# A change to a kernel

A Trainium2 kernel in raw Bass. Each change is traced through the code before it is run; then its result is given, and at the end why.

## The inputs

From the reference program:

~~~python
kernel_name = 'mk_metaformer_d2_conv_nchw2048_r4_c9b098'
~~~

The reference program's inputs, by name, type and shape:

~~~text
x: float32 [16, 512, 16, 12]
L0_conv_A: float32 [512, 512]
L0_conv_W1_t: float32 [8192, 10]
L0_conv_W2_t: float32 [10, 8192]
L0_conv_W1_c: float32 [6144, 10]
L0_conv_W2_c: float32 [10, 6144]
L0_conv_W1_s: float32 [192, 10]
L0_conv_W2_s: float32 [10, 192]
L0_conv_W_gcn: float32 [16, 16]
L0_conv_tcn_w: float32 [16, 16, 1, 3]
L0_conv_tcn_b: float32 [16]
L0_conv_res_w: float32 [16, 16, 1, 1]
L0_conv_res_b: float32 [16]
L0_conv_ln_g: float32 [16]
L0_conv_ln_b: float32 [16]
L0_ffn_Wr: float32 [8, 512]
L0_ffn_Wg: float32 [8, 352, 512]
L0_ffn_Wu: float32 [8, 352, 512]
L0_ffn_Wd: float32 [8, 512, 352]
L1_conv_A: float32 [512, 512]
L1_conv_W1_t: float32 [8192, 10]
L1_conv_W2_t: float32 [10, 8192]
L1_conv_W1_c: float32 [6144, 10]
L1_conv_W2_c: float32 [10, 6144]
L1_conv_W1_s: float32 [192, 10]
L1_conv_W2_s: float32 [10, 192]
L1_conv_W_gcn: float32 [16, 16]
L1_conv_tcn_w: float32 [16, 16, 1, 3]
L1_conv_tcn_b: float32 [16]
L1_conv_res_w: float32 [16, 16, 1, 1]
L1_conv_res_b: float32 [16]
L1_conv_ln_g: float32 [16]
L1_conv_ln_b: float32 [16]
L1_ffn_w_up: float32 [1024, 512]
L1_ffn_w_down: float32 [512, 1024]
~~~

## The kernel

This version passes the check below. Parts that the changes do not touch are left out, as marked.

~~~python
from contextlib import ExitStack
import numpy as np
import concourse.bass as bass
from concourse import mybir
F32 = mybir.dt.float32
F32R = mybir.dt.float32r
BF16 = mybir.dt.bfloat16
I32 = mybir.dt.int32
U32 = mybir.dt.uint32
ALU = mybir.AluOpType
ACT = mybir.ActivationFunctionType
AX = mybir.AxisListType.X
B, N, C, T = 16, 512, 16, 12
CT = C * T
# ... lines 15 to 20 left out
P = 128
NK = N // P
HALF = CT // 2
TH = T // 2
TILES = B * 2
HB = B // 2
E = 8
INNER = 352
TOKENS = B * CT
CAP = int(1.25 * (TOKENS * 2 / E))
SLOTS = E * CAP
ST = 120
EST = CAP // ST
ST_TILES = E * EST
SN = 480
IK = [(0, 128), (128, 128), (256, 96)]
# ... lines 37 to 60 left out
class Semaphores:
    def __init__(self, nc):
        self.nc, self.live, self.ctx = nc, [], ExitStack()
    def __call__(self, phase, names):
        out = []
        for n in names.split():
            base, _, count = n.partition("*")
            made = [self.ctx.enter_context(self.nc.semaphore(f"{phase}_{base}_{i}")) for i in range(int(count or 1))]
# ... lines 69 to 72 left out
        self.old, self.retired, self.live, self.ctx = self.live, self.ctx, [], ExitStack()
# ... lines 74 to 78 left out
class Constants:
    def __init__(self, nc, s, d, gate_rows):
        self.nc, self.s = nc, s
        (self.ident_in, self.loaded) = s.sems("consts", "ident_in loaded")
        self.pairs = [
# ... lines 84 to 86 left out
            (s.wr[:, :, :], d["Wr"].rearrange("(k p) e -> p k e", p=P)),
# ... lines 88 to 101 left out
    def fill(self):
        self.nc.vector.memset(self.s.mhalf[:, :], -0.5)
        self.nc.vector.memset(self.s.c15[:, :, :], 1.5)
        self.nc.vector.memset(self.s.ones[:, :], 1.0)
def conv_loads(eng, s, d, L, loaded):
    p = lambda n: d[f"L{L}_conv_{n}"]
    wgT, tw, rwT, bias2 = staged(s)
    loads = [
# ... lines 110 to 113 left out
        (s.lng[:, :], p("ln_g").to_broadcast([P, O])),
        (s.lnb[:, :], p("ln_b").to_broadcast([P, O])),
# ... lines 116 to 128 left out
class ConvWeights:
    AT = 2 * CT
    BATCH = 9
    def __init__(self, nc, s, L, loaded):
        self.nc, self.s, self.loaded = nc, s, loaded
        (self.prep_done, self.replicas_done, self.mix_done, self.mix_taken) = s.sems(
# ... lines 135 to 138 left out
    def prepare(self, dve):
        nc, s = self.nc, self.s
        wgT, tw, rwT, bias2 = staged(s)
        self.step = Chain(dve, self.prep_done)
        dve.wait_ge(self.loaded, 16 * CONV_LOADS)
        nc.vector.tensor_scalar(s.wm[:, :, 0:KR], s.wm[:, :, 0:KR], 1.0 / float(np.sqrt(np.float32(CT))), None, ALU.mult)
        nc.vector.tensor_copy(self.lhs_g.rearrange("p (t c) -> p t c", t=T),
                              wgT.unsqueeze(1).to_broadcast([C, T, C])).then_inc(self.replicas_done, 1)
        nc.vector.tensor_copy(self.lhs_i.rearrange("p (t c) -> p t c", t=T),
                              s.ident[0:C, 0:C].unsqueeze(1).to_broadcast([C, T, C])).then_inc(self.replicas_done, 1)
        self.step(nc.vector.tensor_tensor(bias2[:, 0:O], bias2[:, 0:O], bias2[:, O:2 * O], ALU.add))
        nc.vector.tensor_copy(
            s.res[HALF:HALF + 1, :, :].rearrange("p h (t o) -> p (h t) o", o=O),
            bias2[:, 0:O].unsqueeze(1).to_broadcast([1, T, O]))
    def tensor(self, pe, ps):
        nc = self.nc
        _, tw, rwT, _ = staged(self.s)
# ... lines 156 to 168 left out
    def mix(self, h, dt):
        nc, s, step = self.nc, self.s, self.step
        rows = lambda x, n: x.unsqueeze(1).to_broadcast([HALF, n, O])
        mask = s.tmask[:, h, dt, :].unsqueeze(2).to_broadcast([HALF, T, O])
# ... lines 173 to 177 left out
        else:
            step(nc.vector.tensor_tensor(tm, tap, mask, ALU.mult))
            step(nc.vector.tensor_tensor(mix, mix, tm, ALU.add))
# ... lines 181 to 187 left out
def own_time(s, n):
    return s.tmask[:, 0, 1, 0:TH].unsqueeze(2).to_broadcast([HALF, TH, n])
def turns(eng, turn):
    turn(-2, 0, -1, second=False, third=False)
    turn(-1, 1, -1, third=False)
    with eng.Fori(0, B // 2 - 1) as i:
        turn(i * 2, 0, i)
        turn(i * 2 + 1, 1, i)
    turn(B - 2, 0, B // 2 - 1, first=False)
    turn(B - 1, 1, B // 2 - 1, first=False, second=False)
def keep_awake(nc, s, out, n):
    for _ in range(n):
        nc.tensor.matmul(out, s.ident[:, :], s.ident[:, :], start=True, stop=True)
STAT_STEPS = 4
def node_stats(nc, s, step, q, eps):
    even, odd = s.bst[0:HALF, :, 1:3], s.bst[0:HALF, :, 4:6]
    nc.vector.tensor_tensor(s.mv[0:HALF, q, :, :], even, odd, ALU.add)
    step(nc.vector.tensor_tensor(s.dm[0:HALF, :], s.bst[0:HALF, :, 1], s.bst[0:HALF, :, 4], ALU.subtract))
    step(nc.vector.scalar_tensor_tensor(out=s.dm[0:HALF, :], in0=s.dm[0:HALF, :], scalar=0.25,
                                        in1=s.dm[0:HALF, :], op0=ALU.mult, op1=ALU.mult))
    step(nc.vector.scalar_tensor_tensor(out=s.dm[0:HALF, :], in0=s.mv[0:HALF, q, :, 1], scalar=1.0 / N,
                                        in1=s.dm[0:HALF, :], op0=ALU.mult, op1=ALU.add))
    return nc.vector.tensor_scalar(s.vt[0:HALF, q, :], s.dm[0:HALF, :], eps, None, ALU.add)
def minus_mean(nc, s, dve, rstd_done, shift_done, b, q):
    dve.wait_ge(rstd_done, ready(b))
    nc.vector.scalar_tensor_tensor(out=s.nm[0:HALF, q, :], in0=s.mv[0:HALF, q, :, 0], scalar=-0.5,
                                   in1=s.rs[0:HALF, q, :], op0=ALU.mult, op1=ALU.mult).then_inc(shift_done, 1)
def since(eng, sem, n):
    if n > 0:
        eng.wait_ge(sem, n)
def stats_of(nc, s, step, rows, q, eps):
    nc.vector.bn_stats(s.bst[0:HALF, 0, :], rows[0])
    step(nc.vector.bn_stats(s.bst[0:HALF, 1, :], rows[1]))
    nc.vector.bn_aggr(s.mv[0:HALF, q, 0, :], s.bst[0:HALF, 0, :])
    step(nc.vector.bn_aggr(s.mv[0:HALF, q, 1, :], s.bst[0:HALF, 1, :]))
    return nc.vector.tensor_scalar(s.vt[0:HALF, q, :], s.mv[0:HALF, q, :, 1], eps, None, ALU.add)
def root(nc, s, q):
    return nc.gpsimd.tensor_tensor(s.rs[0:HALF, q, :], s.vt[0:HALF, q, :], s.mhalf[0:HALF, :], ALU.pow)
def shift(nc, s, q):
    return nc.vector.scalar_tensor_tensor(out=s.nm[0:HALF, q, :], in0=s.mv[0:HALF, q, :, 0], scalar=-1.0,
                                          in1=s.rs[0:HALF, q, :], op0=ALU.mult, op1=ALU.mult)
def halves_of(*tensors):
    return [t[0:HALF, h, :] for t in tensors for h in range(2)]
def pairs(flat):
# ... lines 232 to 257 stand in the diff
                load(0)
                load(1)
                if consts:
                    consts.rest(sp)
                load(2)
                load(3)
                for b in range(B):
                    if prefetch and b == 4:
                        prefetch(sp)
                    sp.wait_ge(xn_done, b + 1)
                    for h in range(2):
                        sp.dma_start(xn_rows[b][:, h, :], xn[b % 4][h]).then_inc(sent[b % 4], 16)
                    if b + 4 < B:
                        load(b + 4)
                for z in range(4):
                    sp.wait_ge(sent[z], B // 4 * 32)
                if consts:
                    consts.landed(sp)
            @block.tensor
            def _(pe):
                if consts:
                    consts.identity(pe)
                def turn_slab(b):
                    pe.wait_ge(xa_in[b % 4], (b // 4 + 1) * 16)
                    since(pe, xn_done, b - D + 1)
                    if route:
                        since(pe, raw_done, b - D + 1)
                    for h in range(2):
                        for k in range(NK):
                            last = nc.tensor.transpose(psx[b % D][0:HALF, h, P * k:P * k + P],
# ... lines 288 to 300 stand in the diff
                    for k in range(NK):
                        for h in range(2):
                            c0 = CT * (k % 2) + HALF * h
# ... lines 304 to 309 stand in the diff
                    if tail and b == tail.BATCH:
                        since(pe, nodes_sb, b)
# ... lines 312 to 326 stand in the diff
                            turn_slab(b + D)
                        if b == B - 2:
                            since(pe, xn_done, B - 1)
# ... lines 330 to 357 stand in the diff
                        statistics(b)
                    if tail and b == tail.BATCH:
                        consts.landed(dve)
                        tail.prepare(dve)
                    if tail and b == tail.BATCH + 2:
                        tail.take(dve, psa)
# ... lines 364 to 377 stand in the diff
            def _(act):
                def keep_raw(b):
                    act.wait_ge(var_done, b + 1)
                    since(act, kept[b % 3], b // 3 * 32)
                    for h in range(2):
                        last = nc.scalar.activation(raw[b % 3][h], psx[b % D][0:HALF, h, :], ACT.Copy)
# ... lines 384 to 394 stand in the diff
                    nc.scalar.activation(
                        s.shared[:, b * (NK * CT):(b + 1) * (NK * CT)].rearrange("p (a x) -> p a x", a=2),
                        psa[:, :, 0:2 * CT], ACT.Copy).then_inc(nodes_sb, 1)
                def send_raw(b):
                    act.wait_ge(raw_done, b + 1)
                    for h in range(2):
                        act.dma_start(keep[b][:, h, :], raw[b % 3][h]).then_inc(kept[b % 3], 16)
                for b in range(B + 1):
                    if route and b < B:
                        keep_raw(b)
                    if b < B:
                        apply_norm(b)
                    if route and b < B:
                        send_raw(b)
                    if not route and b > 0:
                        copy_nodes(b - 1)
                for z in range(3) if route else ():
                    act.wait_ge(kept[z], len(range(z, B, 3)) * 32)
def small_attention(nc, s, tag, chan, clear=False, ternary=None):
    W, X = (C, T) if chan else (T, C)
    n_all, n_half = B * W, HB * W
    w = s.wc if chan else s.wt
    scale = 1.0 / float(np.sqrt(np.float32(N * X)))
    xa = s.shared[:, 0:B * NK * CT].rearrange("p (b k x w) -> p b k x w", b=B, k=NK, w=W)
    mask = s.maskc if chan else s.maskt
    with ExitStack() as ctx:
        (proj_done, proj_sb, chosen, uv_done, score_done, chain_done, expd, probs, turned, turned_sb, folded) = s.sems(
            tag,
            "proj_done proj_sb chosen uv_done score_done chain_done expd probs turned turned_sb folded")
        psp = ctx.enter_context(nc.psum_tensor(f"{tag}_psp", [P, 512], F32))
        pss = [ctx.enter_context(nc.psum_tensor(f"{tag}_pss{g}", [P, 512], F32)) for g in range(2)]
        pst = [ctx.enter_context(nc.psum_tensor(f"{tag}_pst{g}", [P, 512], F32)) for g in range(2)]
        psf = [ctx.enter_context(nc.psum_tensor(f"{tag}_psf{g}", [P, 512], F32)) for g in range(2)]
        part = s.z0[:, :, :].rearrange("p k x -> p (k x)")[:, 0:n_all]
        fold = (lambda h: s.foldc[:, :]) if chan else (lambda h: s.foldt[0:n_half, h, :])
        halves = range(1) if chan else range(2)
        with nc.Block() as block:
            @block.sync
            def _(sp):
                if ternary:
                    ternary.loads(sp)
                if clear:
                    s.sems.clear_retired(sp)
            @block.tensor
            def _(pe):
                for x in range(X):
                    for k in range(NK):
                        last = nc.tensor.matmul(psp[PROJ * k:PROJ * k + PROJ, 0:n_all], w[:, k, x, :],
                                                xa[:, :, k, x, :],
# ... lines 444 to 468 left out
            def _(act):
# ... lines 470 to 473 left out
                for g in range(2):
                    act.wait_ge(chain_done, 2 * g + 2)
                    nc.scalar.activation(s.sp[0:n_half, g, 0:n_half], s.st[0:n_half, g, 0:n_half], ACT.Exp,
                                         bias=s.sm[0:n_half, g:g + 1],
                                         accum_out=s.sl[0:n_half, g:g + 1]).then_inc(expd, 1)
            @block.vector
            def _(dve):
# ... lines 481 to 483 left out
                for g in range(2):
                    dve.wait_ge(score_done, g + 1)
                    step(nc.vector.scalar_tensor_tensor(out=s.st[0:n_half, g, 0:n_half], in0=pss[g][0:n_half, 0:n_half],
                                                        scalar=scale, in1=mask[0:n_half, 0:n_half],
                                                        op0=ALU.mult, op1=ALU.add))
# ... lines 489 to 508 left out
def mix_channels(nc, s, tag, xn_rows, d, L, ternary=None):
    with ExitStack() as ctx:
        (xn_in, big_done, mixed, out_done, late) = s.sems(
# ... lines 512 to 514 left out
        psm = [ctx.enter_context(nc.psum_tensor(f"{tag}_ps{q}", [P, 2, 512], F32)) for q in range(2)]
        psq = ctx.enter_context(nc.psum_tensor(f"{tag}_psq", [P, 512], F32)) if ternary else None
        with nc.Block() as block:
# ... lines 518 to 530 left out
            def _(dve):
                dve.sem_inc(big_done, LEAD)
                def big_matrix(b):
                    if b >= 2:
                        dve.wait_ge(mixed, ready(b - 2))
                    for h in range(2):
                        last = nc.vector.tensor_tensor(
                            big[b % 2][0:HALF, h, :].rearrange("p (c t) -> p c t", t=T),
                            s.rct[0:HALF, b * C:b * C + C].unsqueeze(2).to_broadcast([HALF, C, T]),
                            s.tmask[:, h, 1, :].unsqueeze(1).to_broadcast([HALF, C, T]), ALU.mult)
# ... lines 541 to 593 left out
def graph_conv(nc, s, tag, xn_rows, x_in, x_out, prefetch=None):
    with ExitStack() as ctx:
        (xn_in, xr_in, sent, kron_done, kw_done, kw_sb, uv_done, uv_high, uv_sb, z_done, z_sb,
         score_done, nmax_done, expd, probs, probs_turned, probs_turned_sb, y_done, relu_done, stats_done,
         recip_done, sq_done,
         guess_done, newton_done, rstd_done, scaled, out_done, base_done, gained) = s.sems(
# ... lines 600 to 603 left out
            "guess_done newton_done rstd_done scaled out_done base_done gained")
        xnT, xr, kron, kw = [s.xnT0, s.xnT1], [s.xr0, s.xr1], [s.k0, s.k1], [s.kw0, s.kw1]
        u, v, z, y, dv, sq = [s.u0, s.u1], [s.v0, s.v1], [s.z0, s.z1], [s.y0, s.y1], [s.d0, s.d1], s.sqr
        e, pr, pt = [s.e0, s.e1], [s.p0, s.p1], [s.pt0, s.pt1]
        pss = [ctx.enter_context(nc.psum_tensor(f"{tag}_s{j}", [P, 512], F32)) for j in range(2)]
        pst = [ctx.enter_context(nc.psum_tensor(f"{tag}_t{j}", [P, 512], F32)) for j in range(2)]
        psz = ctx.enter_context(nc.psum_tensor(f"{tag}_z", [P, 2, 512], F32))
        psy = ctx.enter_context(nc.psum_tensor(f"{tag}_y", [P, 2, 512], F32))
# ... lines 612 to 614 left out
        lanes = lambda t: flat(t).unsqueeze(2).to_broadcast([P, NK * T, O])
        gain = lambda t: t[:, :].unsqueeze(1).to_broadcast([P, T, O])
        with nc.Block() as block:
# ... lines 618 to 663 left out
            def _(pe):
                for sem in (kw_done, uv_done, z_done, score_done, probs_turned, y_done):
                    pe.sem_inc(sem, LEAD)
                keep_awake(nc, s, psy[:, 0, 0:P], 4)
# ... lines 668 to 720 left out
                def turn(b, q, i, softmax=True, project=True, norm=True, kron=True, total=True):
# ... lines 722 to 727 left out
                    if project and not softmax:
                        keep_awake(nc, s, psy[:, 0, 0:P], 3)
# ... lines 730 to 735 left out
                    if project and not softmax:
                        keep_awake(nc, s, psy[:, 0, 0:P], 12)
# ... lines 738 to 752 left out
            def _(dve):
# ... lines 754 to 771 left out
                def kron_matrix(b, q):
                    dve.wait_ge(kw_done, free(b, 2))
                    for h in range(2):
                        last = nc.vector.tensor_tensor(
                            kron[q][0:HALF, h, :].rearrange("p (t c) -> p t c", t=T),
                            s.rc[0:HALF, bass.ds(b * C, C)].unsqueeze(1).to_broadcast([HALF, T, C]),
                            s.rt[0:HALF, h, bass.ds(b * T, T)].unsqueeze(2).to_broadcast([HALF, T, C]), ALU.mult)
                    last.then_inc(kron_done, 1)
                def split_uv(b, q):
                    dve.wait_ge(uv_high, ready(b))
                    dve.wait_ge(score_done, (b - 2) * NK + NK + LEAD)
                    for out, high, c, rows in ((u[q], s.uh, 0, psz[0:KR, 1, :]),
                                               (v[q], s.vh, 1, psz[VROW:NPROJ, 1, :])):
                        last = nc.vector.scalar_tensor_tensor(out=out[0:KR, :], in0=high[0:KR, :],
                                                              scalar=s.lowmask[0:KR, c:c + 1], in1=rows,
                                                              op0=ALU.mult, op1=ALU.add)
                    last.then_inc(uv_sb, 1)
                def centre(b, q):
                    step.begin(b * NORM_STEPS)
                    dve.wait_ge(relu_done, ready(b))
                    step(nc.vector.tensor_reduce(flat(s.mu), oct_(y[q]), AX, ALU.add))
# ... lines 793 to 795 left out
                def variance(b, q):
# ... lines 797 to 799 left out
                    step(nc.vector.tensor_reduce(flat(s.var), oct_(sq), AX, ALU.add))
                    step(nc.vector.tensor_scalar(s.var[:, :, :], s.var[:, :, :], 1.0 / O, 1e-5, ALU.mult, ALU.add))
# ... lines 802 to 804 left out
                    nc.vector.tensor_scalar(s.rstd[:, :, :].bitcast(I32), s.guess[:, :, :], -1.0,
                                            float(0x5F3759DF), ALU.mult, ALU.add).then_inc(guess_done, 1)
                    assert step.k == NORM_STEPS
                def divide(b, q):
                    dve.wait_ge(rstd_done, ready(b))
                    nc.vector.tensor_tensor(oct_(dv[q]), oct_(dv[q]), lanes(s.rstd),
                                            ALU.mult).then_inc(scaled, 1)
                def residual(b, q, i):
# ... lines 813 to 815 left out
                    nc.vector.tensor_tensor(y[q][:, :, :], dv[q][:, :, :], xr[q][:, :, :], ALU.add).then_inc(out_done, 1)
# ... lines 817 to 846 left out
            def _(pool):
                pool.sem_inc(base_done, LEAD)
                pool.sem_inc(gained, LEAD)
                pool.sem_inc(rstd_done, LEAD)
                chain = Chain(pool, newton_done)
                with pool.Fori(0, B // 2) as i:
                    for q in range(2):
                        b = i * 2 + q
                        pool.wait_ge(xr_in[q], dma_ready(i))
                        for k in range(NK):
                            v_ = xr[q][:, k, :].rearrange("p (t o) -> p t o", o=O)
                            last = nc.gpsimd.tensor_tensor(v_, v_, gain(s.lnb), ALU.add)
# ... lines 859 to 869 left out
                        last.then_inc(rstd_done, 1)
# ... lines 871 to 876 left out
            def _(act):
# ... lines 878 to 894 left out
                def row_exp(b, k):
# ... lines 896 to 898 left out
                    nc.scalar.activation(e[k % 2][:, :], pss[k % 2][:, :], ACT.Exp,
                                         bias=s.nm2[:, k % 2:k % 2 + 1],
# ... lines 901 to 941 left out
def expert_weights(sp, s, d, e):
    sp.dma_start(s.gu[:, :, 0:INNER], d["Wg"][e].rearrange("(k p) i -> p k i", p=P)).then_inc(s.gu_in, 16)
    sp.dma_start(s.gu[:, :, INNER:], d["Wu"][e].rearrange("(k p) i -> p k i", p=P)).then_inc(s.gu_in, 16)
    for c, (at, size) in enumerate(IK):
        sp.dma_start(s.wd[0:size, c, :], d["Wd"][e, at:at + size, :]).then_inc(s.wd_in, 16)
def route(nc, s, d, gate_rows):
    G = TILES * E
    with ExitStack() as ctx:
        (consts_in, chain_done, expd, chosen, counted, gated, gates_out, hots, hots_high, hots_kind, used,
         tabled) = s.sems(
            "rt",
            "consts_in chain_done expd chosen counted gated gates_out hots hots_high hots_kind used tabled")
        def sb(name, shape, dt=F32):
            return ctx.enter_context(nc.sbuf_tensor("r_" + name, shape, dt))
        iota, tri = sb("iota", [HALF, E]), sb("tri", [HALF, 2, 2, HALF])
        key, gate, cand, left = (sb(n, [HALF, TILES, E]) for n in ("key", "gate", "cand", "left"))
        hot = [sb("hot0", [HALF, TILES, E]), sb("hot1", [HALF, TILES, E])]
        tot, run, place = sb("tot", [HALF, B, E]), sb("run", [HALF, B, E]), sb("place", [HALF, TILES, E])
        top, idx, gval, rank, keep = (sb(n, [HALF, TILES]) for n in ("top", "idx", "gval", "rank", "keep"))
        ones = sb("one", [HALF, B])
        tokens = sb("tokens", [HALF, 2, TILES])
        iota_row, iota_col = sb("iota_row", [HALF, ST]), sb("iota_col", [HALF, ST_TILES])
        row, col = sb("row", [HALF, TILES]), sb("col", [HALF, TILES])
        made, token, gate_at, spare = (sb(n, s_) for n, s_ in (("made", [ST, 3 * ST_TILES]), ("token", [ST, ST_TILES]),
                                                                ("gate_at", [ST, ST_TILES]), ("spare", [ST, ST_TILES])))
        row_hot = [sb(f"row_hot{c}", [HALF, TILES, ST], BF16) for c in range(2)]
        col_hot = [sb(f"col_hot{c}", [HALF, TILES, ST_TILES], BF16) for c in range(2)]
        col_tok = [sb(f"col_tok{c}", [HALF, TILES, 3, ST_TILES], BF16) for c in range(2)]
        pre = [ctx.enter_context(nc.psum_tensor(f"rt_pre{c}", [P, 512], F32)) for c in range(2)]
        all_ = [ctx.enter_context(nc.psum_tensor(f"rt_all{c}", [P, 512], F32)) for c in range(2)]
# ... lines 972 to 974 left out
        cube = lambda ps: ps[0:HALF, 0:G].rearrange("p (j e) -> p j e", e=E)
        lg = s.logits[:, :].rearrange("p (j e) -> p j e", e=E)
        iota3 = iota[:, :].unsqueeze(1).to_broadcast([HALF, TILES, E])
        with nc.Block() as block:
            @block.sync
            def _(sp):
# ... lines 981 to 986 left out
                for c in range(2):
                    at = TOKENS * (c + 1)
# ... lines 989 to 999 left out
            def _(act):
                act.wait_ge(chain_done, 3)
                nc.scalar.activation(gate[:, :, :], key[:, :, :], ACT.Exp).then_inc(expd, 1)
                for c in range(2):
                    act.wait_ge(hots, 2 * c + 1)
                    nc.scalar.activation(col_tok[c][:, :, 2, :], col_hot[c][:, :, :], ACT.Copy,
                                         scale=float(c + 1)).then_inc(hots_kind, 1)
# ... lines 1007 to 1030 left out
            def _(dve):
# ... lines 1032 to 1100 left out
                V.scalar_tensor_tensor(out=s.table[:, 1, :], in0=kind, scalar=float(TOKENS), in1=gate_at[:, :],
                                       op0=ALU.mult, op1=ALU.add).then_inc(tabled, 1)
                step(V.scalar_tensor_tensor(out=spare[:, :], in0=kind, scalar=0.0, in1=spare[:, :],
                                            op0=ALU.is_equal, op1=ALU.mult))
                V.tensor_tensor(s.table[:, 2, :], token[:, :], spare[:, :], ALU.add).then_inc(tabled, 1)
                dve.wait_ge(tabled, 3)
def experts(nc, s, d, tokens, gate_rows, sums):
# ... lines 1108 to 1111 left out
    with ExitStack() as ctx:
        (x_in, sent, gates_in, index_done, places_done, turned, x_high, x_low, gu_high, gu_low, wd_high, wd_low,
         gate_done, up_done, sig_done, half_done, h_done, h_high, h_low, down_done, y_sb) = s.sems(
# ... lines 1115 to 1117 left out
        def sb(name, shape, dt=F32):
            return ctx.enter_context(nc.sbuf_tensor("x_" + name, shape, dt))
        def ps(name):
            return [ctx.enter_context(nc.psum_tensor(f"ex_{name}{q}", [P, 512], F32)) for q in range(2)]
# ... lines 1122 to 1142 left out
        with nc.Block() as block:
            @block.sync
            def _(sp):
# ... lines 1146 to 1149 left out
                s.sems.clear_retired(sp)
            @block.gpsimd
            def _(pool):
# ... lines 1153 to 1166 left out
                def scatter(e, ts):
# ... lines 1168 to 1170 left out
                    for t in ts:
                        pool.wait_ge(y_sb, ready(e * EST + t))
                        nc.gpsimd.indirect_dma_start(sums, row(places[e % 2][:, 1, t:t + 1]), yo[t % 4][:, :], None,
                                                     compute_op=ALU.add).then_inc(sent[t % 4], 16)
# ... lines 1175 to 1186 left out
                for j in range(4):
                    pool.wait_ge(sent[j], scattered(E))
            @block.tensor
            def _(pe):
# ... lines 1191 to 1200 left out
                def hidden(e, q, c, j):
                    n, z = e * NH + c * nIK + j, (c * nIK + j) % 2
                    at, size = IK[j]
# ... lines 1204 to 1240 left out
            def _(dve):
# ... lines 1242 to 1248 left out
                def low_rows(e, q, t):
                    dve.wait_ge(x_high, ready(e * EST + t))
                    at = slice(ST * t, ST * t + ST)
                    nc.vector.tensor_tensor(xl[q][:, :, at], pst[t % 2][:, 0:NK * ST].rearrange("p (k x) -> p k x", k=NK),
                                            xh[q][:, :, at], ALU.subtract).then_inc(x_low, 1)
# ... lines 1254 to 1264 left out
                def hidden(e, c, j):
                    n, z = e * NH + c * nIK + j, (c * nIK + j) % 2
                    size = IK[j][1]
                    at = slice(SN * c, SN * c + SN)
# ... lines 1269 to 1278 left out
                    nc.vector.tensor_copy(hh[0:size, j, at], hf[z][0:size, :]).then_inc(h_high, 1)
# ... lines 1280 to 1317 left out
            def _(act):
# ... lines 1319 to 1344 left out
                def send(e, q, t, reused):
# ... lines 1346 to 1351 left out
                    nc.scalar.activation(yo[t % 4][:, :], psd[t % 2][0:ST, :], ACT.Identity,
                                         scale=gate[q][:, t:t + 1]).then_inc(y_sb, 1)
# ... lines 1354 to 1370 left out
def combine(nc, s, tag, raw_rows, eps, xn_rows, x_nodes, prefetch, tail):
    with ExitStack() as ctx:
        (row_in, sent, kept, chain_done, var_done, rstd_done, shift_done, xn_done, raw_turned, back_turned, nodes_sb,
         x_sb) = s.sems(
# ... lines 1375 to 1378 left out
        xn = pairs(halves_of(s.xnT0, s.xnT1) + [t[0:HALF, :] for t in (s.pt0, s.pt1)])
        x2 = [s.xa0, s.xa1, s.xr0]
        psa = [ctx.enter_context(nc.psum_tensor(f"{tag}_a{q}", [P, 2, 512], F32)) for q in range(2)]
        psx = [ctx.enter_context(nc.psum_tensor(f"{tag}_x{q}", [P, 2, 512], F32)) for q in range(2)]
        with nc.Block() as block:
            @block.sync
            def _(sp):
# ... lines 1386 to 1392 left out
                for b in range(B):
# ... lines 1394 to 1398 left out
                    for h in range(2):
                        sp.dma_start(xn_rows[b][:, h, :], xn[b % 3][h]).then_inc(sent[b % 3], 16)
# ... lines 1401 to 1403 left out
            def _(pool):
                for b in range(B):
                    pool.wait_ge(var_done, b + 1)
                    since(pool, xn_done, b - 1)
                    root(nc, s, b % 2).then_inc(rstd_done, 1)
                tail.gpsimd()
            @block.vector
            def _(dve):
                step = Chain(dve, chain_done)
                def copy_nodes(b):
                    dve.wait_ge(back_turned, b + 1)
                    nc.vector.tensor_copy(
                        s.shared[:, b * (NK * CT):(b + 1) * (NK * CT)].rearrange("p (a x) -> p a x", a=2),
                        psa[b % 2][:, :, 0:2 * CT]).then_inc(nodes_sb, 1)
                def take_shift(b):
                    dve.wait_ge(rstd_done, b + 1)
                    shift(nc, s, b % 2).then_inc(shift_done, 1)
# ... lines 1421 to 1437 left out
            def _(pe):
# ... lines 1439 to 1449 left out
                def turn_back(b):
                    pe.wait_ge(xn_done, b + 1)
                    since(pe, nodes_sb, b - 1)
                    node_major(xn[b % 3], psa[b % 2], back_turned)
# ... lines 1454 to 1468 left out
            def _(act):
                def apply_norm(b):
                    act.wait_ge(shift_done, b + 1)
                    since(act, back_turned, b - 2)
                    since(act, sent[b % 3], b // 3 * 32)
                    for h in range(2):
                        last = nc.scalar.activation(xn[b % 3][h], raw[b % 4][h], ACT.Identity,
                                                    bias=s.nm[0:HALF, b % 2, h:h + 1], scale=s.rs[0:HALF, b % 2, h:h + 1])
                    last.then_inc(xn_done, 1)
                def copy_x(b):
                    act.wait_ge(raw_turned, b + 1)
                    since(act, kept[b % 3], b // 3 * 16)
                    nc.scalar.activation(x2[b % 3][:, :, :].rearrange("p (a k) x -> p a (k x)", a=2),
                                         psx[b % 2][:, :, 0:2 * CT], ACT.Copy).then_inc(x_sb, 1)
# ... lines 1483 to 1489 left out
class Ternary:
    CHUNK = 512
    CHUNKS = NK * UP // CHUNK
    def __init__(self, nc, s, d, loaded):
        self.nc, self.s, self.d, self.loaded = nc, s, d, loaded
        (self.chain_done, self.summed) = s.sems("qw", "chain_done summed")
# ... lines 1496 to 1499 left out
    def loads(self, eng):
        up, down = self.d["w_up"].rearrange("(k p) i -> k p i", p=P), self.d["w_down"].rearrange("(k p) n -> k p n", p=P)
        for c in range(self.CHUNKS):
            at = self.CHUNK * (c % 2)
            eng.dma_start(self.raw[c], up[c // 2][:, at:at + self.CHUNK]).then_inc(self.loaded, 16)
# ... lines 1505 to 1507 left out
        self.step = Chain(dve, self.chain_done)
# ... lines 1509 to 1516 left out
        nc, s, step = self.nc, self.s, self.step
# ... lines 1518 to 1526 left out
    def round(self, cs):
        nc, s, step = self.nc, self.s, self.step
# ... lines 1529 to 1535 left out
        for c in cs:
            at = self.CHUNK * (c % self.CHUNKS)
            nc.vector.tensor_scalar((s.wup, s.wdn)[c // self.CHUNKS][:, at:at + self.CHUNK], self.raw[c], -1.0, None, ALU.max)
def feed_forward(nc, s, x_in, x_out):
    SQ_STEPS = 3
    with ExitStack() as ctx:
        (slab_in, xr_in, sent, raw_turned, stats_done, quant_done, square_steps, var_done,
         rstd_done, shift_done,
         tn_done, q1f_done, q1_done, q1_turned, q1_sb, dq_done, up_done, relu_done, squared, sq_scaled, scale2_done,
         q2_done, q2_turned, q2_sb, factors, down_done, scaled, back_turned, out_done) = s.sems(
# ... lines 1546 to 1550 left out
        def sb(name, shape, dt=F32):
            return ctx.enter_context(nc.sbuf_tensor(f"ff_{name}", shape, dt))
        def pair(name, shape, dt=F32):
            return [sb(f"{name}{q}", shape, dt) for q in range(2)]
        xa, xr, yo = (pair(n, [P, NK, CT]) for n in ("xa", "xr", "yo"))
# ... lines 1556 to 1565 left out
        s.bst, s.mv, s.dm = sb("bst", [P, 2, 6]), sb("mv", [P, 2, 2, 2]), sb("dm", [P, 2])
        s.vt, s.nm, s.rs = sb("vt", [P, 2, 2]), sb("nm", [P, 2, 2]), sb("rs", [P, 2, 2])
        psx = ctx.enter_context(nc.psum_tensor("ff_x", [P, 2, 512], F32))
# ... lines 1569 to 1586 left out
        with nc.Block() as block:
            @block.sync
            def _(sp):
# ... lines 1590 to 1593 left out
                def load(b, q):
                    sp.wait_ge(raw_turned, free(b, 2))
                    sp.dma_start(xa[q][:, :, :], x_in[b]).then_inc(slab_in[q], 16)
# ... lines 1597 to 1690 left out
            def _(dve):
                for sem in (var_done, shift_done, q1f_done, q1_sb, dq_done, scale2_done, q2_done[0], q2_sb, factors,
# ... lines 1693 to 1742 left out
                def residual(b, q, h, i):
# ... lines 1744 to 1748 left out
                    V.tensor_tensor(yo[q][:, :, :].rearrange("p k (c t) -> p k t c", t=T)[:, :, TH * h:TH * h + TH, :],
                                    in_time(psf[:, 0:NK * HALF].rearrange("p (k x) -> p k x", k=NK)),
                                    in_time(xr[q][:, :, HALF * h:HALF * h + HALF]), ALU.add).then_inc(out_done, 1)
# ... lines 1752 to 1777 left out
            def _(pool):
                pool.sem_inc(rstd_done, LEAD)
                with pool.Fori(0, B // 2) as i:
                    for q in range(2):
# ... lines 1782 to 1784 left out
                        nc.gpsimd.tensor_tensor(s.rs[0:HALF, q, :], s.vt[0:HALF, q, :], s.mhalf[0:HALF, :],
                                                ALU.pow).then_inc(rstd_done, 1)
            @block.scalar
            def _(act):
                for sem in (tn_done, relu_done, sq_scaled, scaled, q1_done, q2_done[1]):
                    act.sem_inc(sem, LEAD)
                def normalised(b, q):
                    act.wait_ge(shift_done, ready(b))
                    act.wait_ge(q1f_done, free(b, 2))
                    for h in range(2):
                        last = nc.scalar.activation(tn[q][:, h, :], psx[0:HALF, h, :], ACT.Identity,
                                                    bias=s.nm[0:HALF, q, h:h + 1], scale=s.rs[0:HALF, q, h:h + 1])
                    last.then_inc(tn_done, 1)
                def round_q1(b, q):
                    act.wait_ge(q1f_done, ready(b))
                    act.wait_ge(q1_turned, free(b, 2))
                    nc.scalar.activation(q1[q][:, :, :], q1f[:, :, :], ACT.Identity,
                                         bias=s.minus_magic[0:HALF, 0:1]).then_inc(q1_done, 1)
                def relu(b, q, h):
# ... lines 1804 to 1807 left out
                    nc.scalar.activation(r[h][:, :], psu[0:HALF, :, :].rearrange("p c x -> p (c x)"), ACT.Relu,
                                         scale=dq[q][:, h:h + 1]).then_inc(relu_done, 1)
# ... lines 1810 to 1814 left out
                def scale_square(b, q, h):
# ... lines 1816 to 1818 left out
                    nc.scalar.activation(sq[q][h][:, :], sq[q][h][:, :], ACT.Identity, bias=s.magic[0:HALF, 0:1],
                                         scale=sc2[:, h:h + 1]).then_inc(sq_scaled, 1)
                def round_squares(b, q, h):
# ... lines 1822 to 1824 left out
                    nc.scalar.activation(q2[q][h][:, :], sq[q][h][:, :], ACT.Identity,
                                         bias=s.minus_magic[0:HALF, 0:1]).then_inc(q2_done[h], 1)
                def scale_out(b, q, h):
# ... lines 1828 to 1831 left out
                    nc.scalar.activation(od[h][:, :], psd[0:HALF, :], ACT.Identity,
                                         scale=f2[q][:, h:h + 1]).then_inc(scaled, 1)
# ... lines 1834 to 1857 left out
def conv_buffers(nc, s, ctx, L):
    def sb(name, shape, dt=F32):
        return ctx.enter_context(nc.sbuf_tensor(f"L{L}_{name}", shape, dt))
# ... lines 1861 to 1875 left out
    s.sqr = sb("sqr", [P, NK, CT])
    s.na = sb("na", [P, NK, CT])
# ... lines 1878 to 1900 left out
    s.sp = sb("sp", [P, 2, P])
# ... lines 1902 to 1909 left out
    s.mv = sb("mv", [P, 2, 2, 2])
    s.vt = sb("vt", [P, 2, 2])
    s.nm = sb("nm", [P, 2, 2])
    s.rs = sb("rs", [P, 2, 2])
# ... lines 1914 to 1952 left out
def build(nc, d, out):
# ... lines 1954 to 1962 left out
    s.sems = Semaphores(nc)
    def sb(ctx, name, shape, dt=F32):
        return ctx.enter_context(nc.sbuf_tensor("s_" + name, shape, dt))
    with ExitStack() as top:
# ... lines 1967 to 1973 left out
        s.mhalf = sb(top, "mhalf", [P, 2])
        s.c15 = sb(top, "c15", [P, NK, T])
        s.ones = sb(top, "ones", [P, P])
        s.wr = sb(top, "wr", [P, NK, E])
        s.logits = sb(top, "logits", [HALF, TILES * E])
# ... lines 1979 to 1983 left out
        with ExitStack() as ctx:
            conv_buffers(nc, s, ctx, 0)
            (loaded,) = s.sems("loads0", "loaded")
# ... lines 1987 to 1995 left out
        with ExitStack() as ctx:
            s.sems.retire()
            s.gu, s.wd = sb(ctx, "gu", [P, NK, 2 * INNER]), sb(ctx, "wd", [P, len(IK), N])
            (s.gu_in, s.wd_in) = s.sems("weights", "gu_in wd_in")
            route(nc, s, d, gate_rows)
            experts(nc, s, d, xn_rows, gate_rows, sums)
            s.sems.reuse()
        with ExitStack() as ctx:
# ... lines 2004 to 2007 left out
            with ExitStack() as conv:
                conv_buffers(nc, s, conv, 1)
                (loaded,) = s.sems("loads1", "loaded")
# ... lines 2011 to 2013 left out
                s.sems.retire()
                (quantised,) = s.sems("loads2", "ternary")
                ternary = Ternary(nc, s, d, quantised)
                small_attention(nc, s, "c1", True, clear=True, ternary=ternary)
                s.sems.reuse()
# ... lines 2019 to 2022 left out
        s.sems.ctx.close()
# ... lines 2024 to 2067 left out
~~~

## The check

Each version is built for the chip and then run in the instruction-level simulator with its race detector on. The run must end, and the outputs must be finite and agree with the reference within bounds. A version can fail by a data race, a semaphore race, a deadlock, NaN or inf, wrong values, a read of memory that it has not written, or a refusal by the build. The simulator fills memory that was never written with NaN and refuses most reads of bytes that still belong to an earlier tile.

## Change 1, to the kernel above

~~~diff
--- before.py
+++ after.py
@@ -232,26 +232,29 @@
     return [(flat[i], flat[i + 1]) for i in range(0, len(flat), 2)]
 def normalise(nc, s, tag, src, eps, xn_rows, keep=None, prefetch=None, consts=None, tail=None):
     route = keep is not None
-    D = 2 if route else 3
+    D = 3
     with ExitStack() as ctx:
         (xa_in, sent, kept, slab_turned, stats_done, var_done, rstd_done, shift_done, xn_done, xn_turned,
-         nodes_sb, logits_done, raw_done) = s.sems(
+         nodes_sb, logits_done, raw_done, column_sums) = s.sems(
             tag,
             "xa_in*4 sent*4 kept*3 slab_turned stats_done var_done rstd_done shift_done xn_done "
-            "xn_turned nodes_sb logits_done raw_done")
+            "xn_turned nodes_sb logits_done raw_done column_sums")
         xa = [s.xa0, s.xa1, s.xr0, s.xr1]
         xn = pairs(halves_of(s.xnT0, s.xnT1) + [t[0:HALF, :] for t in (s.e0, s.e1, s.p0, s.p1)])
         raw = pairs(halves_of(s.raw0, s.raw1) + [t[0:HALF, :] for t in (s.pt0, s.pt1)])
-        na = [s.na, s.sqr]
+        if route:
+            rs_of, nm_of = (ctx.enter_context(nc.sbuf_tensor(f"{tag}_{n}", [HALF, B, 2], F32)) for n in ("rs", "nm"))
+            wr_sum = ctx.enter_context(nc.sbuf_tensor(f"{tag}_wr_sum", [HALF, E], F32))
+            shifted = ctx.enter_context(nc.sbuf_tensor(f"{tag}_shifted", [HALF, TILES, E], F32))
         psx = [ctx.enter_context(nc.psum_tensor(f"{tag}_psx{q}", [P, 2, 512], F32)) for q in range(D)]
-        psa = ctx.enter_context(nc.psum_tensor(f"{tag}_psa", [P, 2, 512], F32))
+        psa = None if route else ctx.enter_context(nc.psum_tensor(f"{tag}_psa", [P, 2, 512], F32))
         psl, unread = ([ctx.enter_context(nc.psum_tensor(f"{tag}_{n}", [P, 512], F32)) for n in ("psl", "unread")]
                        if route else (None, None))
         with nc.Block() as block:
             @block.sync
             def _(sp):
                 def load(b):
-                    since(sp, slab_turned, b - 3)
+                    since(sp, logits_done if route else slab_turned, b - 3)
                     sp.dma_start(xa[b % 4][:, :, :], src[b]).then_inc(xa_in[b % 4], 16)
                 if consts:
                     consts.first(sp)
@@ -288,13 +291,17 @@
                                                        xa[b % 4][:, k, HALF * h:HALF * h + HALF], s.ident[:, :])
                     last.then_inc(slab_turned, 1)
                 def logits(b):
-                    pe.wait_ge(nodes_sb, b + 1)
                     for h in range(2):
                         at = E * (2 * b + h)
                         for k in range(NK):
-                            last = nc.tensor.matmul(psl[0:HALF, at:at + E], na[b % 2][:, k, HALF * h:HALF * h + HALF],
+                            last = nc.tensor.matmul(psl[0:HALF, at:at + E], xa[b % 4][:, k, HALF * h:HALF * h + HALF],
                                                     s.wr[:, k, :], start=(k == 0), stop=(k == NK - 1))
                     last.then_inc(logits_done, 1)
+                def sum_columns():
+                    for k in range(NK):
+                        last = nc.tensor.matmul(unread[0:HALF, 256:256 + E], s.ones[:, 0:HALF], s.wr[:, k, :],
+                                                start=(k == 0), stop=(k == NK - 1))
+                    last.then_inc(column_sums, 1)
                 def turn_back(b):
                     pe.wait_ge(xn_done, b + 1)
                     since(pe, nodes_sb, b)
@@ -304,6 +311,8 @@
                             last = nc.tensor.transpose(psa[:, k // 2, c0:c0 + HALF], xn[b % 4][h][:, P * k:P * k + P],
                                                        s.ident[0:HALF, 0:HALF])
                     last.then_inc(xn_turned, 1)
+                if route:
+                    sum_columns()
                 for b in range(D):
                     turn_slab(b)
                 for b in range(B):
@@ -312,15 +321,10 @@
                         tail.tensor(pe, psa)
                         tail.taken(pe)
                     if route:
+                        logits(b)
+                        keep_awake(nc, s, unread[:, 0:P], 2)
                         if b + D < B:
                             turn_slab(b + D)
-                        keep_awake(nc, s, unread[:, 0:P], 1)
-                        turn_back(b)
-                        keep_awake(nc, s, unread[:, 0:P], 1)
-                        since(pe, nodes_sb, b)
-                        if b > 0:
-                            logits(b - 1)
-                        keep_awake(nc, s, unread[:, 0:P], 1)
                     else:
                         turn_back(b)
                         if b + D < B:
@@ -330,28 +334,27 @@
                             keep_awake(nc, s, psx[b % D][:, 0, 0:P], 6)
                 if not route:
                     keep_awake(nc, s, psx[(B - 2) % D][:, 0, 0:P], 3)
-                if route:
-                    logits(B - 1)
             @block.vector
             def _(dve):
                 step = Chain(dve, stats_done)
                 if consts:
                     consts.fill()
-                def copy_nodes(b):
-                    dve.wait_ge(xn_turned, b + 1)
-                    since(dve, logits_done, b - 1)
-                    nc.vector.tensor_copy(na[b % 2][:, :, :].rearrange("p (a k) x -> p a (k x)", a=2),
-                                          psa[:, :, 0:2 * CT]).then_inc(nodes_sb, 1)
                 def take_shift(b):
                     dve.wait_ge(rstd_done, b + 1)
-                    shift(nc, s, b % 2).then_inc(shift_done, 1)
+                    if route:
+                        nc.vector.scalar_tensor_tensor(out=nm_of[:, b, :], in0=s.mv[0:HALF, b % 2, :, 0], scalar=-1.0,
+                                                       in1=rs_of[:, b, :], op0=ALU.mult,
+                                                       op1=ALU.mult).then_inc(shift_done, 1)
+                    else:
+                        shift(nc, s, b % 2).then_inc(shift_done, 1)
                 def statistics(b):
                     dve.wait_ge(slab_turned, b + 1)
                     stats_of(nc, s, step, [psx[b % D][0:HALF, h, :] for h in range(2)], b % 2,
                              eps).then_inc(var_done, 1)
+                if route:
+                    dve.wait_ge(column_sums, 1)
+                    nc.vector.tensor_copy(wr_sum[:, :], unread[0:HALF, 256:256 + E])
                 for b in range(B + 2):
-                    if route and 0 <= b - 2 < B:
-                        copy_nodes(b - 2)
                     if 0 <= b - 1 < B:
                         take_shift(b - 1)
                     if b < B:
@@ -364,14 +367,25 @@
                     if tail and b > tail.BATCH + 2:
                         tail.mix(*divmod(b - tail.BATCH - 3, 3))
                 if route:
+                    per_tile = lambda t: t[:, :, :].rearrange("p b h -> p (b h)").unsqueeze(2).to_broadcast([HALF, TILES, E])
+                    cube = lambda t: t.rearrange("p (j e) -> p j e", e=E)
+                    dve.wait_ge(shift_done, B)
+                    nc.vector.tensor_tensor(shifted[:, :, :], wr_sum[:, :].unsqueeze(1).to_broadcast([HALF, TILES, E]),
+                                            per_tile(nm_of), ALU.mult)
                     dve.wait_ge(logits_done, B)
-                    nc.vector.tensor_copy(s.logits[:, :], psl[0:HALF, 0:TILES * E])
+                    step(nc.vector.tensor_tensor(cube(s.logits[:, :]), cube(psl[0:HALF, 0:TILES * E]), per_tile(rs_of),
+                                                 ALU.mult))
+                    nc.vector.tensor_tensor(cube(s.logits[:, :]), cube(s.logits[:, :]), shifted[:, :, :], ALU.add)
             @block.gpsimd
             def _(pool):
                 for b in range(B):
                     pool.wait_ge(var_done, b + 1)
                     since(pool, xn_done, b - 1)
-                    root(nc, s, b % 2).then_inc(rstd_done, 1)
+                    if route:
+                        nc.gpsimd.tensor_tensor(rs_of[:, b, :], s.vt[0:HALF, b % 2, :], s.mhalf[0:HALF, :],
+                                                ALU.pow).then_inc(rstd_done, 1)
+                    else:
+                        root(nc, s, b % 2).then_inc(rstd_done, 1)
                 if tail:
                     tail.gpsimd()
             @block.scalar
@@ -384,11 +398,14 @@
                     last.then_inc(raw_done, 1)
                 def apply_norm(b):
                     act.wait_ge(shift_done, b + 1)
-                    since(act, xn_turned, b - 3)
+                    if not route:
+                        since(act, xn_turned, b - 3)
                     since(act, sent[b % 4], b // 4 * 32)
                     for h in range(2):
-                        last = nc.scalar.activation(xn[b % 4][h], psx[b % D][0:HALF, h, :], ACT.Identity,
-                                                    bias=s.nm[0:HALF, b % 2, h:h + 1], scale=s.rs[0:HALF, b % 2, h:h + 1])
+                        bias, scale = ((nm_of[:, b, h:h + 1], rs_of[:, b, h:h + 1]) if route else
+                                       (s.nm[0:HALF, b % 2, h:h + 1], s.rs[0:HALF, b % 2, h:h + 1]))
+                        last = nc.scalar.activation(xn[b % 4][h], psx[b % D][0:HALF, h, :], ACT.Identity, bias=bias,
+                                                    scale=scale)
                     last.then_inc(xn_done, 1)
                 def copy_nodes(b):
                     act.wait_ge(xn_turned, b + 1)
~~~

### Trace

1. The diff, hunk by hunk.
- Set-up: `D = 3` always; new semaphore `column_sums`; `na` dropped; for route, SBUF tensors `rs_of`, `nm_of`, `wr_sum`, `shifted`; `psa` only when not route.
- `load`: waits on `logits_done` for route.
- PE: `logits` takes `xa[b % 4]` and loses its `nodes_sb` wait; `sum_columns` writes `unread[0:96, 256:264]`; `turn_back` leaves the route loop.
- PE loop: `logits(b)`, two `keep_awake` matmuls into `unread[:, 0:128]`, then `turn_slab(b + D)`.
- DVE: `copy_nodes` removed, `take_shift` writes `nm_of`, an early copy `unread` to `wr_sum`, a new logits tail.
- Pool: `rs_of` instead of `s.rs`.
- ACT: bias and scale from `nm_of` and `rs_of`; the `xn_turned` wait goes for route.

2. PSUM space. Route has 3 `psx` tensors of two banks, plus `psl` and `unread`: 6 + 1 + 1 = 8 banks. Non-route has 6 + 2 = 8. The Trainium skill's page "PSUM — Partial Sum Buffer" gives 8 banks of 2 KiB per partition, so both fit. SBUF grows by 128 + 128 + 32 + 1024 = 1312 bytes per partition; the total cannot be formed, because buffer sizes are left out.

3. Can a load overwrite `xa` while `logits` reads it? `load(4)` waits for `logits_done` >= 1, which is `logits(0)`, the last reader of `xa[0]`; `turn_slab(0)` is earlier on PE, whose matmuls complete in program order. `load(15)` waits for 12, that is `logits(11)`, and 11 % 4 = 3 = 15 % 4. The reuse is covered. `logits(b)` has its data because `turn_slab(b)` already waited on `xa_in[b % 4]` in the same stream.

4. Could this form a cycle? SP at b = 0 waits `xn_done` >= 1, sends, then `load(4)` waits `logits_done` >= 1. PE needs only slabs 0 to 2 to reach `logits(0)`, and all four first loads are unconditional. `turn_slab(3)` needs `xn_done` and `raw_done` >= 1, from slab 0's statistics, root and activation, none of which waits on slab 3. In a middle trip, `turn_slab(8)` follows `logits(5)` and waits for 6; slab 8 is loaded at SP's b = 4, after `xn_done` 5 and `logits_done` 5. The last, `turn_slab(15)` at b = 12, waits for 13. No cycle appears.

5. Removed waits. ACT no longer waits `xn_turned`, but route has no `turn_back` left to read `xn`; the other reader is the send, closed by `since(act, sent[b % 4], b // 4 * 32)`. DVE's `copy_nodes` waits protected `na` and `psa`, which route no longer touches. `psx` reuse has `xn_done` and `raw_done`, and both follow `var_done`, so DVE's reads are covered too.

6. New statistics. Pool writes `rs_of[:, b, :]` and increments `rstd_done`; `take_shift` waits for b + 1 before reading it and writing `nm_of[:, b, :]`. ACT waits `shift_done` >= b + 1. `vt[b % 2]` is rewritten by `statistics(b + 2)`, after DVE waited on `rstd_done` for b. Each slab has its own `rs_of` and `nm_of` slot, so they bring no reuse hazard.

7. Arithmetic and operands. The new result is rs·Σ x·wr + nm·Σ wr, with nm = -mean·rs: the same sum as over normalised rows. Column 8·(2b + h) in `psl` matches the flattened "(b h)" order of `per_tile`. `s.ones[:, 0:96]` against `s.wr[:, k, :]` gives [96, 8]. The final product has one PSUM input, which is legal for VectorE; Pool's operands are all SBUF.

8. DVE's tail. `dve.wait_ge(shift_done, B)` covers `nm_of`, and the far earlier `wr_sum` copy in the same queue. The PSUM product is wrapped in `step` before the add reads `s.logits` and `shifted`; the body of `Chain` is left out. `logits_done` >= 16 covers all groups in `psl`.

9. Who fills `s.ones` and `s.wr` before `sum_columns`? `consts.fill()` and the constant DMAs do. The calls of `normalise` are left out, so their order cannot be shown; nothing printed contradicts an earlier non-route call having filled them.

10. The bank `unread`. PE issues `sum_columns()`, whose last matmul increments `column_sums`. DVE does `dve.wait_ge(column_sums, 1)` and `tensor_copy(wr_sum[:, :], unread[0:HALF, 256:256 + E])`. That orders PE's sums before DVE's read. Is DVE's read ordered before PE's next write of the bank?

11. After `sum_columns`, PE runs `turn_slab(0)`, `(1)`, `(2)`. Their `since` arguments are b - 2 = -2, -1, 0, so none is emitted; only `xa_in` waits remain, and those are met by DMAs. Then b = 0: `logits(0)` has no wait, and `keep_awake(nc, s, unread[:, 0:P], 2)` writes columns 0 to 127, partitions 0 to 127. The first PE wait that depends on DVE is in `turn_slab(3)`, issued after those two matmuls. So nothing orders the `wr_sum` read before them.

12. Are these the same memory? Columns 256 to 263 and 0 to 127 do not overlap in bytes, and `start=True` clears bits, not data, so the value would survive. But `unread` is [P, 512] F32, exactly one bank, and quadrants 0 to 2 are shared. The skill's PSUM page says a TensorE write and a VectorE read of one bank × quadrant collide even at disjoint columns, and asks for a semaphore guard by bank. No semaphore does that here. From b = 1 on, `turn_slab(3)`'s `xn_done` wait orders the copy through `shift_done`, since DVE issued it first.

13. Does timing hide it? PE must get through three slabs' DMAs and 24 transposes before `keep_awake`, so DVE probably reads much earlier in a typical run. That is a likelihood, not an order. A detector working from ordering edges and banks would report it; one that compares only bytes, or only real overlap, would not.

14. Weighing. Slab reuse, deadlock, formula and operands close on the printed waits. The one open fault is the unordered PE write and DVE read of the `unread` bank in the first trip. The forecast is a PSUM bank conflict reported as a data race, with real doubt because the bytes are disjoint and the accesses are far apart in time.

Verdict before the run: it fails with a data race (chance of passing: 44 in 100).

### Result

The version failed with a data race.

~~~text
PsumBankConflict: PSUM bank conflict (core 0): PE WRITE(n1_unread) and the earlier DVE READ(n1_unread) both use PSUM bank 7, partitions 0-31, and nothing orders them: the earlier instruction is DVE instruction #592 and engine PE is only synchronized with DVE instructions through #591.
Prior Instruction I-3561 : DVE TensorCopy wait:S[n1_column_sums_0]>=1 out=[dt.float32@n1_wr_sum_set:[[8, 96], [1, 8]]] in=[dt.float32@n1_unread_set+256:[[512, 96], [1, 8]]] 
Current Instruction I-3263 :  PE Matmult out=[dt.float32@n1_unread_set:[[512, 128], [1, 128]]] in=[dt.float32@s_ident_set:[[128, 128], [1, 128]], dt.float32@s_ident_set:[[128, 128], [1, 128]]] start_tensor_calc=True stop_tensor_calc=True tile_size=(128, 128) tile_position=(0, 0) 
~~~

## Trying a fix

Steps 11 and 12 found it: DVE #592, the `wr_sum` copy, reads `unread`, PSUM bank 7, while PE's `keep_awake` Matmult writes columns 0 to 127 there. PE is synchronized only through #591. The copy needs an increment that PE awaits.

~~~diff
--- before.py
+++ after.py
@@ -323,4 +323,6 @@
                     if route:
                         logits(b)
+                        if b == 0:
+                            pe.wait_ge(column_sums, 2)
                         keep_awake(nc, s, unread[:, 0:P], 2)
                         if b + D < B:
@@ -354,5 +356,5 @@
                 if route:
                     dve.wait_ge(column_sums, 1)
-                    nc.vector.tensor_copy(wr_sum[:, :], unread[0:HALF, 256:256 + E])
+                    nc.vector.tensor_copy(wr_sum[:, :], unread[0:HALF, 256:256 + E]).then_inc(column_sums, 1)
                 for b in range(B + 2):
                     if 0 <= b - 1 < B:
~~~

PE adds one to `column_sums` and DVE the second, after its wait for 1, so PE's wait for 2 proves the copy done before bank 7 is rewritten. The copy depends only on `sum_columns`, already issued, so no cycle forms. Later trips follow on PE. No memory is added. The remaining risk is a hidden fault, chiefly rounding in the rearranged logits that changes a routing choice; a pass is likely. Chance of passing: 84 in 100.

The patched version passed the check.

The pass confirms that PE's wait for `column_sums` at 2 orders the `wr_sum` copy before the first `keep_awake` write, and that no later fault had been hidden in this check. The patched version was not run on a chip. It cures the fault: the order is real and the new logits path stays whole. It gives up only the freedom of the first filler matmuls to start before the copy ends. The printed lines show no other place to mend.

## Why change 1 failed

The rule that decides the case, in the Trainium skill's PSUM page, is that accesses by two engines to one bank and partition quadrant need an order, disjoint columns included. Before the change nothing printed read `unread`: only PE wrote it, so its fillers needed no wait on another engine.

On a chip the page's collision needs the accesses to coincide. Three slabs of transposes lie between, so overlap is possible but improbable; not run.

The trace in hindsight. The forecast of the failure was right: steps 10 to 12 decided it, and they hold. Recounted: 8 banks, 1312 bytes, 24 transposes (3 slabs of 8), and `xn_done` waits of 1, 6 and 13 for slabs 3, 8 and 15. The result settles step 13's doubt: for these two PSUM accesses by different engines the detector goes by ordering edges and banks, not by bytes. The patched version's pass settles for the simulator step 9's open point on `s.ones` and `s.wr`, which rested on left-out calls, and step 8's on the unseen `Chain` body.

To carry over. When a scratch PSUM bank written by unguarded filler matmuls is given a value that another engine reads, check that a wait on TensorE proves that read done before the next write to any column of the bank in the quadrants that were read, since disjoint columns do not separate them.
